# A change to a kernel

A Trainium2 kernel in raw Bass. Each change is traced through the code before it is run; then its result is given, and at the end why.

## The inputs

From the reference program:

~~~python
kernel_name = 'mk_decoder_postln_d4_seqx_r8_f91a09'
~~~

The reference program's inputs, by name, type and shape:

~~~text
x: float32 [16, 128, 256]
ctx_2048: float32 [16, 128, 256]
mask_BxS2_bk0: bool [16, 128]
L0_attn_Wq: float32 [256, 256]
L0_attn_Wk: float32 [256, 256]
L0_attn_Wv: float32 [256, 256]
L0_attn_Wo: float32 [256, 256]
L0_ffn_router_w: float32 [256, 16]
L0_ffn_router_b: float32 [16]
L0_ffn_expert_w: float32 [256, 256]
L0_ffn_expert_b: float32 [256]
L1_attn_w_qkvz: float32 [6144, 256]
L1_attn_w_ba: float32 [32, 256]
L1_attn_conv_w: float32 [4096, 4]
L1_attn_dt_bias: float32 [16]
L1_attn_A_log: float32 [16]
L1_attn_norm_weight: float32 [128]
L1_attn_w_out: float32 [256, 2048]
L1_xattn_time_decay: float32 [256]
L1_xattn_time_first: float32 [256]
L1_ffn_gate_w: float32 [16, 256]
L1_ffn_w_gate: float32 [16, 256, 176]
L1_ffn_w_up: float32 [16, 256, 176]
L1_ffn_w_down: float32 [16, 176, 256]
L1_ffn_sw_gate: float32 [256, 352]
L1_ffn_sw_up: float32 [256, 352]
L1_ffn_sw_down: float32 [352, 256]
L2_attn_wq: float32 [2048, 256]
L2_attn_wk: float32 [512, 256]
L2_attn_wv: float32 [512, 256]
L2_attn_wo: float32 [256, 2048]
L2_xattn_W_qkv: float32 [768, 256]
L2_xattn_W_o: float32 [256, 256]
L2_xattn_beta_q: float32 []
L2_xattn_beta_k: float32 []
L2_xattn_gate: float32 []
L2_xattn_log_tau: float32 []
L2_ffn_w_gate_up: float32 [1408, 256]
L2_ffn_w_down: float32 [256, 704]
L3_attn_w_qkv: float32 [256, 768]
L3_attn_b_qkv: float32 [768]
L3_attn_w_out: float32 [256, 256]
L3_attn_b_out: float32 [256]
L3_xattn_Wh: float32 [2, 128, 128]
L3_xattn_wg_w: float32 [256, 256]
L3_xattn_wo_w: float32 [256, 256]
L3_xattn_gn_gamma: float32 [256]
L3_xattn_gn_beta: float32 [256]
L3_ffn_w1: float32 [1024, 256]
L3_ffn_w2: float32 [256, 1024]
~~~

## The kernel

This version passes the check below. Parts that the changes do not touch are left out, as marked.

~~~python
from contextlib import ExitStack
import math
import numpy as np
import concourse.bass as bass
from concourse import mybir
F32 = mybir.dt.float32
BF16 = mybir.dt.bfloat16
U32 = mybir.dt.uint32
I32 = mybir.dt.int32
U8 = mybir.dt.uint8
ALU = mybir.AluOpType
ACT = mybir.ActivationFunctionType
AX = mybir.AxisListType
B, S, D = 16, 128, 256
DC = D // 128
TOK = B * S
GROUP = 4
NEG = -1.0e30
class Shared:
    def __init__(self, nc, ctx, dram):
        self.nc, self.dram = nc, dram
        self.turn_next = True
        def sb(name, shape, dt=F32):
            return ctx.enter_context(nc.sbuf_tensor(name, shape, dt))
# ... lines 25 to 28 left out
        self.ident = sb("ident", [128, 128])
        self.identb = sb("identb", [128, 128], BF16)
        self.ones = sb("ones", [128, 128])
# ... lines 32 to 35 left out
        self.scratch = sb("ln_scratch", [128, 1])
# ... lines 37 to 40 left out
def hold(ctx, g, sublayer):
# ... lines 42 to 53 left out
    if sublayer is layer1_moe:
        second = ctx.enter_context(g.nc.sbuf_tensor("more_weights_ahead", [128, 6144], F32))
# ... lines 56 to 59 left out
class Layer:
# ... lines 61 to 70 left out
    def sb(self, name, shape, dt=F32):
        return self.ctx.enter_context(self.nc.sbuf_tensor(f"{self.name}_{name}", shape, dt))
# ... lines 73 to 123 left out
def dve_moments(v, g, s, t0, t1):
    V = g.nc.vector
    for t in range(t0, t1):
        v.wait_ge(s["ln_stats"], t + 1)
        V.bn_aggr(g.moments[:, t, :], g.stats[:, t, :]).then_inc(s["ln_mean"], 1)
    v.wait_ge(s["ln_mean"], t1)
    V.tensor_scalar(g.rstd[:, t0:t1], g.moments[:, t0:t1, 1], 1e-5, None, ALU.add).then_inc(s["ln_var"], 1)
# ... lines 131 to 136 left out
def act_sqrt(act, g, s, t0, t1, part):
    act.wait_ge(s["ln_var"], part)
    g.nc.scalar.activation(g.rstd[:, t0:t1], g.rstd[:, t0:t1], ACT.Sqrt).then_inc(s["ln_sqrt"], 1)
def dve_invert(v, g, s, t0, t1, part):
    v.wait_ge(s["ln_sqrt"], part)
    g.nc.vector.reciprocal(g.rstd[:, t0:t1], g.rstd[:, t0:t1]).then_inc(s["ln_inverted"], 1)
    v.wait_ge(s["ln_inverted"], part)
def dve_apply(v, g, s, t0, t1):
    for t in range(t0, t1):
        g.nc.vector.tensor_scalar(g.x[:, t, :], g.x[:, t, :], g.moments[:, t, 0:1], g.rstd[:, t:t + 1],
                                  ALU.subtract, ALU.mult).then_inc(s["ln_out"], 1)
HEADS, HD = 16, 16
PAIR = 2
def per_tile(L, name, shape, dt=F32):
# ... lines 151 to 155 left out
def narrow_attention(nc, g, name, rotary):
    HALF_HEADS = HEADS // 2
    RING = 4
    EARLY = 12
    with Layer(nc, name) as L:
# ... lines 161 to 179 left out
        probs = L.sb("probs", [128, HEADS, 128])
        probsT = L.sb("probsT", [128, HEADS, 128])
# ... lines 182 to 188 left out
        def half_banks(h):
            return by_head(ps[:, 2 * h:2 * h + 2, :])
        def heads(t, h):
            return t[:, h * HALF_HEADS:(h + 1) * HALF_HEADS, :]
# ... lines 193 to 226 left out
        def _(act):
# ... lines 228 to 247 left out
            def probs_moved(i, h):
                act.wait_ge(s["probs_turned"], 2 * i + h + 1)
                A(heads(probsT, h), half_banks(h), ACT.Copy).then_inc(s["probs_out"], 1)
# ... lines 251 to 286 left out
        def _(v):
# ... lines 288 to 310 left out
            def normalise(i):
                v.wait_ge(s["back"], i + 1)
                V.reciprocal(sums[:], tokens_back[:, :, HD]).then_inc(s["inverted"], 1)
                v.wait_ge(s["inverted"], i + 1)
                V.tensor_tensor(o[:].rearrange("p (q n) e -> p n q e", n=4), tokens_back[:, :, 0:HD].rearrange("p (n q) e -> p n q e", n=4),
                                bc(sums[:].rearrange("p (n q) -> p n q", n=4), 3, HD), ALU.mult).then_inc(s["normed"], 1)
# ... lines 317 to 323 left out
                V.tensor_tensor(g.x[:, i, :], ps[:, 7, D:2 * D], g.x[:, i, :], ALU.add).then_inc(s["added"], 1)
# ... lines 325 to 365 left out
        def _(pe):
            mm_, turn = nc.tensor.matmul, nc.tensor.transpose
# ... lines 368 to 400 left out
            def turn_probs(i, h):
                pe.wait_ge(s["exped"], 2 * i + h + 1)
                for k in range(HALF_HEADS):
                    mm = turn(half_banks(h)[:, k, :], heads(probs, h)[:, k, :], g.ident[:])
                mm.then_inc(s["probs_turned"], 1)
# ... lines 406 to 472 left out
def layer0_cross(nc, g):
    QUADS = B // GROUP
    EARLY = 12
    with Layer(nc, "l0x") as L:
# ... lines 477 to 479 left out
        probs = L.sb("probs", [128, B, 128])
        probsT = L.sb("probsT", [128, B, 128])
# ... lines 482 to 502 left out
        def _(pe):
# ... lines 504 to 509 left out
            def turn_probs(q):
                pe.wait_ge(s["exped"], q + 1)
                for i in range(q * GROUP, (q + 1) * GROUP):
                    mm = nc.tensor.transpose(ps[:, 2 + q, i % 4 * 128:(i % 4 + 1) * 128], probs[:, i, :], g.ident[:])
                mm.then_inc(s["probs_turned"], 1)
# ... lines 515 to 534 left out
        def _(v):
            V = nc.vector
            def masked(q):
                v.wait_ge(s["scores"], q + 1)
                V.tensor_tensor(sc[:, quad(q), :], ps[:, 2 + q, :].rearrange("p (b n) -> p b n", b=GROUP), cap[:, quad(q), :], ALU.min).then_inc(s["masked"], 1)
# ... lines 540 to 542 left out
                V.tensor_scalar(rowmax[:, quad(q)], rowmax[:, quad(q)], -(D ** -0.5), None, ALU.mult).then_inc(s["lowered"], 1)
# ... lines 544 to 578 left out
        def _(act):
# ... lines 580 to 585 left out
            def probs_moved(q):
                act.wait_ge(s["probs_turned"], q + 1)
                A(probsT[:, quad(q), :], ps[:, 2 + q, :].rearrange("p (b n) -> p b n", b=GROUP), ACT.Copy).then_inc(s["probs_out"], 1)
# ... lines 589 to 604 left out
def layer0_ffn(nc, g):
    SEGS = 8
    LONG = TOK // SEGS
    with Layer(nc, "l0f") as L:
# ... lines 609 to 636 left out
        EARLY = B // 2
# ... lines 638 to 654 left out
        def _(pool):
            nc.gpsimd.memset(zeros[:], 0.0).then_inc(s["zeroed"], 1)
            for n in range(B // 2):
                pool.wait_ge(s["expert_out"], n + 1)
                now = y[:, 2 * n:2 * n + 2, :]
# ... lines 660 to 778 left out
                V.scalar_tensor_tensor(g.x[:, i, :], y[:, i, :], wt[:, at:at + 1], g.x[:, i, :], ALU.mult, ALU.add).then_inc(s["added"], 1)
# ... lines 780 to 809 left out
KH, VH = 8, 16
CONV = 4
QKV = 2 * KH + VH
HALF = VH // 2
ROUNDS = 2 * KH
NB = B // 2
BLK = 16
PITCH = BLK * BLK + BLK
def layer1_delta(nc, g):
    with Layer(nc, "l1a") as L:
# ... lines 820 to 847 left out
        rs = L.sb("rs", [128, VH])
# ... lines 849 to 874 left out
        def heads(t, half):
            return t[:, half * HALF:(half + 1) * HALF, :]
# ... lines 877 to 983 left out
        def _(pe):
# ... lines 985 to 1069 left out
            def round_(i):
                more = i + 1 < ROUNDS
# ... lines 1072 to 1191 left out
        def _(act):
            A = nc.scalar.activation
            def tap(i, u):
# ... lines 1195 to 1198 left out
                now = projected(i, u).rearrange("p (b n) -> p b n", n=S)
# ... lines 1200 to 1235 left out
            def round_(i):
                more = i + 1 < ROUNDS
# ... lines 1238 to 1314 left out
            for h in range(2):
                now = slice(HALF * h, HALF * h + HALF)
# ... lines 1317 to 1325 left out
        def _(v):
# ... lines 1327 to 1373 left out
            def normalise(i, u):
                v.wait_ge(s["norm_in"], 16 * i + 16)
                V.scalar_tensor_tensor(conv[:, u, :], conv[:, u, :], (1.0, 128 ** -0.5)[u], sq[:, u, :], ALU.mult,
                                       ALU.mult).then_inc(s["kq_normed"], 1)
# ... lines 1378 to 1454 left out
            def scale_gated(i, h):
                v.wait_ge(s["g_rs"], i + 1)
                V.tensor_tensor(heads(go, h), heads(go, h), bc(rs[:, HALF * h:HALF * h + HALF], 2, 128), ALU.mult).then_inc(s["normed"], 1)
# ... lines 1458 to 1460 left out
                V.tensor_tensor(t, unit(h).rearrange("p (b n) -> p b n", n=D), t, ALU.add).then_inc(s["added"], 1)
# ... lines 1462 to 1464 left out
            def round_(i):
                more = i + 1 < ROUNDS
# ... lines 1467 to 1499 left out
                for h in range(2):
                    v.wait_ge(s["xT2_made"], 2 * i + h + 1)
                    V.tensor_tensor(heads(xT2, h), half_out(3, h), heads(xT1, h), ALU.add).then_inc(s["xT2_out"], 1)
# ... lines 1503 to 1525 left out
            def layer_norm(half, apply_now):
                done = (NB + 2) * half
                batches = range(NB * half, NB * half + NB)
                now = slice(NB * half, NB * half + NB)
# ... lines 1530 to 1533 left out
                V.tensor_scalar(g.rstd[:, now], g.moments[:, now, 1], 1e-5, None, ALU.add).then_inc(s["ln_mean"], 1)
                v.wait_ge(s["ln_sqrt"], half + 1)
                V.reciprocal(g.rstd[:, now], g.rstd[:, now]).then_inc(s["ln_mean"], 1)
# ... lines 1537 to 1548 left out
            for h in range(2):
                now = rs[:, HALF * h:HALF * h + HALF]
                v.wait_ge(s["g_rs"], ROUNDS + h)
                V.reciprocal(now, now).then_inc(s["g_inverted"], 1)
                v.wait_ge(s["g_inverted"], h + 1)
                V.tensor_tensor(heads(go, h), heads(go, h), bc(now, 2, 128), ALU.mult).then_inc(s["normed"], 1)
# ... lines 1555 to 1559 left out
def layer1_wkv(nc, g):
    with Layer(nc, "l1x") as L:
# ... lines 1562 to 1573 left out
        s = L.sem_set("wh_loaded squared square_out made parcelled sent0 sent1 sent2 sent3 loaded next_loaded zeroed sums_cleared wd_loaded exped slopes_made knots_made slopes chain top_made fresh_arg keep_arg new_arg old_arg fresh_made keep_made new_made old_made "
# ... lines 1575 to 1579 left out
        EARLY = B // 2
# ... lines 1581 to 1646 left out
        def _(act):
# ... lines 1648 to 1660 left out
            A(td[:], td[:], ACT.Exp).then_inc(s["exped"], 1)
# ... lines 1662 to 1665 left out
            for c in range(DC):
                act.wait_ge(s["fresh_arg"], c + 1)
                A(fresh[:], fresh[:], ACT.Exp).then_inc(s["fresh_made"], 1)
                act.wait_ge(s["keep_arg"], c + 1)
                A(keep[:], keep[:], ACT.Exp, scale=-1.0).then_inc(s["keep_made"], 1)
# ... lines 1671 to 1676 left out
                A(new[:, c], new[:, c], ACT.Exp, scale=-1.0).then_inc(s["new_made"], 1)
                act.wait_ge(s["old_arg"], c + 1)
                A(old[:, c], old[:, c], ACT.Exp, scale=-1.0).then_inc(s["old_made"], 1)
# ... lines 1680 to 1686 left out
                for h in range(2):
                    act.wait_ge(s["den_ln"], 2 * c + h + 1)
                    A(piece(den, h), piece(den, h), ACT.Exp, scale=-1.0).then_inc(s["den_inverted"], 1)
# ... lines 1690 to 1697 left out
        def _(v):
# ... lines 1699 to 1705 left out
            now = slice(1, TOK + 1)
            def find_gap(c):
# ... lines 1708 to 1710 left out
                V.tensor_tensor_scan(top[:, now], decay[:], k, 0.0, ALU.add, ALU.max).then_inc(s["top_made"], 1)
# ... lines 1712 to 1718 left out
            def scans(c):
# ... lines 1720 to 1722 left out
                V.tensor_tensor_scan(bb[:, now], keep[:], fresh[:], 0.0, ALU.mult, ALU.add).then_inc(s["b_scanned"], 1)
                v.wait_ge(s["fv_made"], c + 1)
                V.tensor_tensor_scan(aa[:, now], keep[:], fv[:], 0.0, ALU.mult, ALU.add).then_inc(s["a_scanned"], 1)
# ... lines 1726 to 1731 left out
                V.tensor_tensor(x4, x4, ps[:, 2 + n % QUADS, :].rearrange("p (t e) -> p t e", t=GROUP), ALU.add).then_inc(s["added"], 1)
            v.wait_ge(s["exped"], 1)
# ... lines 1734 to 1784 left out
def layer1_moe(nc, g):
    QUADS = B // GROUP
    CHUNKS = (128, 128, SHARED - 256)
    SLOT_HI, SLOT_LO = 8, 16
    RING = 8
    EARLY = 12
    BATCH = EXPERTS // 4
    with Layer(nc, "l1f") as L:
# ... lines 1793 to 1811 left out
        before = L.sb("before", [128, EXPERTS, B + 1], BF16)
# ... lines 1813 to 1829 left out
        spare = ye[:].rearrange("p e n -> p (e n)").bitcast(BF16)
        hot_lo = spare[:, 0:4096].rearrange("p (t n) -> p t n", t=B)
        hot_hi = spare[:, 4096:6144].rearrange("p (t n) -> p t n", t=B)
        hot_p = spare[:, 6144:8192].rearrange("p (t n) -> p t n", t=B)
# ... lines 1834 to 1840 left out
        s = L.sem_set("next_loaded swd_loaded tabled score_padded taken_padded restart_ones restart_made oneb_made zeroed "
                      "logits logits_out logits_turned chain exped taken_made scanned counted hi_made lo_made tokens_made "
# ... lines 1843 to 1852 left out
        def _(sp):
# ... lines 1854 to 1857 left out
            for n in range(4):
                e = slice(n * BATCH, (n + 1) * BATCH)
# ... lines 1860 to 1870 left out
            for q in range(QUADS):
                t = slice(q * GROUP, (q + 1) * GROUP)
# ... lines 1873 to 1909 left out
        def _(pe):
# ... lines 1911 to 1915 left out
            for t in range(4):
                mm = nc.tensor.transpose(ps[:, 7, t * 128:(t + 1) * 128], lgT[:, t * 128:(t + 1) * 128], g.ident[:])
# ... lines 1918 to 1957 left out
            def turn_rows(e):
# ... lines 1959 to 1961 left out
                for c in range(DC):
                    mm = nc.tensor.transpose(ps[:, 6 + e % 2, c * 128:(c + 1) * 128], xe[:, e % RING, c * 128:(c + 1) * 128], g.ident[:])
# ... lines 1964 to 1976 left out
            def turn_mid(e):
# ... lines 1978 to 1980 left out
                nc.tensor.transpose(ps[:, 2 + e % 2, 0:128], mid[:, e % 2, 0:128], g.ident[:])
                nc.tensor.transpose(ps[0:INNER - 128, 2 + e % 2, 128:256], mid[:, e % 2, 128:INNER], g.ident[:]).then_inc(s["ex_mid_turned"], 1)
# ... lines 1983 to 2008 left out
        def _(act):
# ... lines 2010 to 2017 left out
            A(score[:, :, 0:EXPERTS], score[:, :, 0:EXPERTS], ACT.Exp).then_inc(s["exped"], 1)
            shared_silu(0)
            shared_silu(1)
            for n in range(QUADS):
                t = slice(n * GROUP, (n + 1) * GROUP)
# ... lines 2023 to 2051 left out
            A(g.scratch[:], g.ones[:, 0:1], ACT.Sqrt)
            act.wait_ge(s["ln_var"], 1)
            A(g.rstd[:, 0:EARLY], g.rstd[:, 0:EARLY], ACT.Sqrt).then_inc(s["ln_sqrt"], 1)
            act.wait_ge(s["ln_var"], 2)
            A(g.rstd[:, EARLY:B], g.rstd[:, EARLY:B], ACT.Sqrt).then_inc(s["ln_sqrt"], 1)
            act_turn_x(act, g, s["x_turned"], s["x_turned_out"])
        @block.vector
        def _(v):
# ... lines 2060 to 2076 left out
            v.wait_ge(s["exped"], 1)
# ... lines 2078 to 2105 left out
            for n in range(QUADS):
                t = slice(n * GROUP, (n + 1) * GROUP)
# ... lines 2108 to 2111 left out
            def shared_mid(n):
                q, k = n // 3, n % 3
                now = smidT[0:CHUNKS[k], q % 2, k, :]
                v.wait_ge(s["sh_silu"], n + 1)
                V.tensor_tensor(now, now, ps[0:CHUNKS[k], n % 2 * 2 + 1, :], ALU.mult).then_inc(s["sh_mid"], 1)
# ... lines 2117 to 2132 left out
            for e in range(EXPERTS):
                v.wait_ge(s["ex_silu"], e + 1)
                now = mid[:, e % 2, :]
                V.tensor_tensor(now, now, ps[:, e % 2, INNER:2 * INNER], ALU.mult).then_inc(s["ex_mid"], 1)
# ... lines 2137 to 2140 left out
            def add_shared(q):
                for m in (2 * q, 2 * q + 1):
                    v.wait_ge(s["sh_down"], m + 1)
                    now = g.x[:, 2 * m:2 * m + 2, :]
                    V.tensor_tensor(now, now, ps[:, 4 + m % 2, :].rearrange("p (t n) -> p t n", t=2), ALU.add).then_inc(s["sh_done"], 1)
            def add_routed(q):
                t = slice(q * GROUP, (q + 1) * GROUP)
# ... lines 2148 to 2156 left out
            def normalise(t0, t1, part):
                v.wait_ge(s["ln_sqrt"], part)
                link(V.reciprocal(g.rstd[:, t0:t1], g.rstd[:, t0:t1]))
                for t in range(t0, t1):
                    V.tensor_scalar(g.x[:, t, :], g.x[:, t, :], g.moments[:, t, 0:1], g.rstd[:, t:t + 1],
                                    ALU.subtract, ALU.mult).then_inc(s["ln_out"], 1)
# ... lines 2163 to 2185 left out
            normalise(0, 8, 1)
# ... lines 2187 to 2189 left out
            normalise(8, EARLY, 1)
            normalise(EARLY, B, 2)
KV = 4
CLIP, CONTEXTS = 54, 3
def layer2_both(nc, g):
    with Layer(nc, "l2a") as L:
# ... lines 2196 to 2205 left out
        masked = L.sb("masked", [128, HEADS, 128])
        probs = L.sb("probs", [128, HEADS, 128])
        probsT = L.sb("probsT", [128, HEADS, 128])
# ... lines 2209 to 2215 left out
        sx = L.sb("sx", [128, 128])
        work = [L.sb(f"work{n}", [128, 128]) for n in range(2)]
        best = L.sb("best", [128, 8])
        negmax = L.sb("negmax", [128, 1])
        px = L.sb("px", [128, 128])
# ... lines 2221 to 2228 stand in the diff
                      "ln_stats ln_mean ln_var ln_sqrt ln_inverted ln_out")
# ... lines 2230 to 2235 stand in the diff
        inverse = L.sb("inverse", [128, 1408])
        scales = L.sb("scales", [128, 2, 11])
        matrices = [(wt, part, (wt.up, D)[part - 1], (D, wt.inner)[part - 1]) for wt in g.quantised for part in (1, 2)]
        rounds = (CLIP + 7) // 8
        block = L.block()
        def half_banks(h):
            return by_head(ps[:, 2 * h:2 * h + 2, :])
        def heads(t, h):
            return t[:, h * HALF_HEADS:(h + 1) * HALF_HEADS, :]
        def chunked(wt, part):
            return DC if part == 1 else len(wt.chunks)
        def tile(j):
            return slice(j * 128, (j + 1) * 128)
# ... lines 2249 to 2268 left out
        def _(pool):
            for j in range(B):
                if j >= CONTEXTS:
                    pool.wait_ge(s["read_x"], j - CONTEXTS + 1)
                nc.gpsimd.dma_start(ctx[:, j % CONTEXTS, :], g.dram["ctx"][:, j * D:(j + 1) * D]).then_inc(s[f"ctx_in{j % CONTEXTS}"], 16)
        @block.scalar
        def _(act):
# ... lines 2276 to 2278 left out
            def kv_out(i):
                act.wait_ge(s["keys"], i + 1)
# ... lines 2281 to 2285 left out
            def queries_out(i, q):
                act.wait_ge(s["queries"], i * 4 + q + 1)
                A(qT[:, SHARE * q:SHARE * q + SHARE, :].rearrange("p h n -> p (h n)"), ps[:, 4 + q % 2, :], ACT.Copy).then_inc(s["q_out"], 1)
            def exps(i, h):
                act.wait_ge(s["lowered"], i * 2 + (h + 1))
# ... lines 2291 to 2299 stand in the diff
            def scores_x_out(j):
                act.wait_ge(s["sx_made"], j + 1)
                if j == 0:
                    act.wait_ge(s["coef_made"], 1)
                else:
                    act.wait_ge(s["kept_x"], j)
                A(sx[:], ps[:, 7, 256:384], ACT.Identity, scale=coef[:, 0:1]).then_inc(s["sx_out"], 1)
            def exps_x(j):
                act.wait_ge(s["maxed_x"], j + 1)
                if j:
                    act.wait_ge(s["px_turned"], j)
                A(px[:], sx[:], ACT.Exp, bias=negmax[:, 0:1]).then_inc(s["exped_x"], 1)
            def probs_x_out(j):
                act.wait_ge(s["px_turned"], j + 1)
                A(pxT[:], ps[:, 7, 384:512], ACT.Copy).then_inc(s["px_out"], 1)
            def read_x_out(j):
                act.wait_ge(s["read_x"], j + 1)
                A(ox[:].rearrange("p c n -> p (c n)"), ps[:, 7, 0:256], ACT.Copy).then_inc(s["ox_out"], 1)
            def x_out(j):
                act.wait_ge(s["x_turned"], j + 1)
                A(g.xT[:, :, tile(j)], ps[:, 7, 0:256].rearrange("p (c n) -> p c n", c=DC), ACT.Copy).then_inc(s["xT_out"], 1)
            def queries_x_out(j):
                act.wait_ge(s["qx_made"], j + 1)
                A(qx[:].rearrange("p c n -> p (c n)"), ps[:, 7, 0:256], ACT.Copy).then_inc(s["qx_out"], 1)
            def root_x(j):
                act.wait_ge(s["x_var"], j + 1)
# ... lines 2326 to 2372 stand in the diff
            for q in range(4):
                queries_out(0, q)
            for i in range(STEPS):
                step(i)
            act_sqrt(act, g, s, 0, EARLY, 1)
            act_sqrt(act, g, s, EARLY, B, 2)
        @block.vector
        def _(v):
            V = nc.vector
            count = [0]
            def link(ins):
                count[0] += 1
                ins.then_inc(s["chain_x"], 1)
                v.wait_ge(s["chain_x"], count[0])
            def shift(i, h):
                mx = rowmax[:, h * HALF_HEADS:(h + 1) * HALF_HEADS]
                v.wait_ge(s["scores"], i * 2 + (h + 1))
                V.tensor_tensor(heads(masked, h), half_banks(h), bc(maskf[:], 1, HALF_HEADS), ALU.add).then_inc(s["masked"], 1)
                v.wait_ge(s["masked"], i * 2 + (h + 1))
                V.tensor_reduce(mx, heads(masked, h), AX.X, ALU.max).then_inc(s["maxed"], 1)
                v.wait_ge(s["maxed"], i * 2 + (h + 1))
                V.tensor_scalar(mx, mx, -(128 ** -0.5), None, ALU.mult).then_inc(s["lowered"], 1)
            def normalise(i, h):
                rs = rsum[:, h * HALF_HEADS:(h + 1) * HALF_HEADS]
                v.wait_ge(s["exped"], i * 2 + (h + 1))
                V.tensor_scalar(rs, rs, 1e-9, None, ALU.max).then_inc(s["rs"], 1)
                v.wait_ge(s["rs"], i * 4 + (2 * h + 1))
# ... lines 2400 to 2405 stand in the diff
                v.wait_ge(s["added"], j + 1)
                V.bn_stats(g.stats[:, j, :], g.x[:, j, :]).then_inc(s["x_stats"], 1)
                v.wait_ge(s["x_stats"], j + 1)
                V.bn_aggr(g.moments[:, j, :], g.stats[:, j, :]).then_inc(s["x_mean"], 1)
# ... lines 2410 to 2417 left out
            def select(j):
                v.wait_ge(s["sx_out"], j + 1)
                cur = sx
                for k in range(rounds):
                    link(V.max(best[:], cur[:]))
                    if k == 0:
                        V.tensor_scalar(negmax[:], best[:, 0:1], -1.0, None, ALU.mult).then_inc(s["maxed_x"], 1)
                    if k < rounds - 1:
                        link(V.match_replace(work[k % 2][:], best[:], cur[:], -3.0e38))
                        cur = work[k % 2]
                at = CLIP - 1 - 8 * (rounds - 1)
                v.wait_ge(s["exped_x"], j + 1)
                V.scalar_tensor_tensor(px[:], sx[:], best[:, at:at + 1], px[:], ALU.is_ge, ALU.mult, accum_out=sumx[:, 0:1]).then_inc(s["kept_x"], 1)
                v.wait_ge(s["kept_x"], j + 1)
                V.reciprocal(sumx[:], sumx[:]).then_inc(s["inverted_x"], 1)
                v.wait_ge(s["inverted_x"], j + 1)
                V.tensor_scalar(px[:], px[:], sumx[:, 0:1], None, ALU.mult).then_inc(s["normed_x"], 1)
# ... lines 2435 to 2482 left out
            def step(i):
                if i < B:
                    if i:
                        v.wait_ge(s["pv"], i * 2)
                    v.wait_ge(s["v_out"], i + 1)
# ... lines 2488 to 2507 stand in the diff
            dve_invert(v, g, s, 0, EARLY, 1)
            dve_apply(v, g, s, 0, EARLY)
            step(B + 2)
            dve_moments(v, g, s, EARLY, B)
            dve_invert(v, g, s, EARLY, B, 2)
            dve_apply(v, g, s, EARLY, B)
        @block.tensor
        def _(pe):
            mm_, turn = nc.tensor.matmul, nc.tensor.transpose
            def project_kv(i):
# ... lines 2518 to 2520 left out
                mm.then_inc(s["keys"], 1)
# ... lines 2522 to 2525 left out
            def project_q(i, q):
# ... lines 2527 to 2535 left out
                mm.then_inc(s["queries"], 1)
            def scores(i, h):
                pe.wait_ge(s["k_out"], i + 1)
                pe.wait_ge(s["q_out"], i * 4 + 2 * h + 2)
                for q in (2 * h, 2 * h + 1):
# ... lines 2541 to 2554 stand in the diff
                mm.then_inc(s["pv"], 1)
            def output(j):
                pe.wait_ge(s["o_out"], j * 2 + 2)
                if j:
# ... lines 2559 to 2564 left out
            def scores_x(j):
                pe.wait_ge(s["qx_out"], j + 1)
                for c in range(DC):
                    mm = mm_(ps[:, 7, 256:384], qx[:, c, :], g.memT[:, c, tile(j)], start=c == 0, stop=c == 1)
                mm.then_inc(s["sx_made"], 1)
            def turn_probs_x(j):
                pe.wait_ge(s["normed_x"], j + 1)
                pe.wait_ge(s["sx_out"], min(j + 2, B))
                turn(ps[:, 7, 384:512], px[:], g.ident[:]).then_inc(s["px_turned"], 1)
            def read_x(j):
                pe.wait_ge(s["px_out"], j + 1)
                pe.wait_ge(s[f"ctx_in{j % CONTEXTS}"], 16 * (j // CONTEXTS + 1))
                for c in range(DC):
                    mm = mm_(ps[:, 7, c * 128:(c + 1) * 128], ctx[:, j % CONTEXTS, c * 128:(c + 1) * 128], pxT[:], start=True, stop=True)
                mm.then_inc(s["read_x"], 1)
            def output_x(j):
                if j == 0:
                    pe.wait_ge(s["wox_loaded"], 16)
                pe.wait_ge(s["ox_out"], j + 1)
                pe.wait_ge(s["added"], min(j + 3, B))
                if j >= EARLY:
                    pe.wait_ge(s["added_x"], j)
                for c in range(DC):
                    mm = mm_(ps[:, 6, D:2 * D], ox[:, c, :], wox[:, c, :], start=c == 0, stop=c == 1)
                mm.then_inc(s["out_x"], 1)
            def turn_x(j):
                pe.wait_ge(s["x_fresh"], j + 1)
# ... lines 2592 to 2598 stand in the diff
            def queries_x(j):
                if j == 0:
                    pe.wait_ge(s["next_loaded"], 32)
                pe.wait_ge(s["xT_out"], j + 1)
                for m in range(DC):
                    for c in range(DC):
                        mm = mm_(ps[:, 7, m * 128:(m + 1) * 128], wqx[:, c, m * 128:(m + 1) * 128], g.xT[:, c, tile(j)], start=c == 0, stop=c == 1)
# ... lines 2606 to 2645 stand in the diff
                project_q(0, q)
            pe.wait_ge(s["w_loaded"], 16)
            for i in range(STEPS):
                step(i)
class Quantised:
    def __init__(self, nc, ctx, name, inner, halves):
        self.name, self.inner, self.up, self.ternary = name, inner, inner * halves, halves == 1
        self.chunks = [min(128, inner - k) for k in range(0, inner, 128)]
        def sb(part, shape, dt=F32):
            return ctx.enter_context(nc.sbuf_tensor(f"{name}_{part}", shape, dt))
# ... lines 2656 to 2664 left out
def quantised_ffn(nc, g, wt):
# ... lines 2666 to 2669 left out
    EARLY = 12
    with Layer(nc, wt.name) as L:
# ... lines 2672 to 2717 left out
                P.tensor_tensor(g.x[:, i, :], g.x[:, i, :], back[i % 2][:], ALU.add).then_inc(s["added"], 1)
# ... lines 2719 to 2763 left out
        def _(act):
# ... lines 2765 to 2781 left out
            A(g.scratch[:], g.ones[:, 0:1], curve)
# ... lines 2783 to 2788 left out
            for i in range(B):
# ... lines 2790 to 2800 left out
                if i + 2 == B:
                    A(g.scratch[:], g.ones[:, 0:1], ACT.Sqrt)
                if i + 1 == B:
                    act.wait_ge(s["ln_var"], 1)
                    A(g.rstd[:, 0:EARLY], g.rstd[:, 0:EARLY], ACT.Sqrt).then_inc(s["ln_sqrt"], 1)
# ... lines 2806 to 2813 left out
            A(g.rstd[:, EARLY:B], g.rstd[:, EARLY:B], ACT.Sqrt).then_inc(s["ln_sqrt"], 1)
            act_turn_x(act, g, s["x_turned"], s["x_turned_out"], first=DC * 2)
        @block.vector
        def _(v):
# ... lines 2818 to 2866 left out
            def normalise(t0, t1):
                for t in range(t0, t1):
                    V.tensor_scalar(g.x[:, t, :], g.x[:, t, :], g.moments[:, t, 0:1], g.rstd[:, t:t + 1],
                                    ALU.subtract, ALU.mult).then_inc(s["ln_out"], 1)
# ... lines 2871 to 2885 left out
            normalise(0, GROUP)
            scale_down(B - 1)
            normalise(GROUP, EARLY)
# ... lines 2889 to 2892 left out
            normalise(EARLY, B)
RH = 2
def layer3_attention(nc, g):
    HALF_HEADS = HEADS // 2
    RING = 4
    QUADS = B // GROUP
    EARLY = 12
    TILES = 4
    with Layer(nc, "l3a") as L:
# ... lines 2902 to 2916 left out
        probs = L.sb("probs", [128, HEADS, 128])
        probsT = L.sb("probsT", [128, HEADS, 128])
        rowmax = L.sb("rowmax", [128, HEADS])
        s = L.sem_set("loaded wo_loaded shifts_made ones_made mask_made biased qk_proj qk_out v_proj v_out "
                      "scores filled maxed shifted exped probs_turned probs_out pv wide_out back inverted normed "
                      "o_turned o_out out added ln_stats ln_mean ln_var ln_sqrt ln_inverted ln_out x_turned x_turned_out")
# ... lines 2923 to 2927 left out
        def half_banks(h):
            return by_head(ps[:, 2 * h:2 * h + 2, :])
        def heads(t, h):
            return t[:, h * HALF_HEADS:(h + 1) * HALF_HEADS, :]
# ... lines 2932 to 2945 left out
        def _(act):
            A = nc.scalar.activation
            def qk_moved(n):
                act.wait_ge(s["qk_proj"], n + 1)
                now, m = n // TILES % 2, n % TILES // 2
                if n % 2 == 0:
                    A(qT[now][:, m, :], ps[:, qk_bank(n), :], ACT.Identity, bias=shifts[:, m:m + 1]).then_inc(s["qk_out"], 1)
                else:
                    for odd in range(2):
                        ins = A(kT[now][:, m, odd, :], ps[:, qk_bank(n), :], ACT.Identity, bias=k_shift[:, m, odd:odd + 1],
                                scale=parity[:, odd:odd + 1])
                    ins.then_inc(s["qk_out"], 1)
            def exps(i, h):
                act.wait_ge(s["shifted"], 2 * i + h + 1)
                A(heads(probs, h), heads(shifted, h), ACT.Exp, scale=HD ** -0.5).then_inc(s["exped"], 1)
            def probs_moved(i, n):
                act.wait_ge(s["probs_turned"], 4 * i + n + 1)
                A(probsT[:, 4 * n:4 * n + 4, :].rearrange("p q n -> p (q n)"), ps[:, 4, :], ACT.Copy).then_inc(s["probs_out"], 1)
            def wide_moved(i):
                act.wait_ge(s["pv"], i + 1)
                A(wideT[:], ps[:, 6, :].rearrange("p (q n) -> p q n", n=128), ACT.Copy).then_inc(s["wide_out"], 1)
            def output_moved(i):
                act.wait_ge(s["o_turned"], i + 1)
                A(oT[:], ps[:, 7, 0:D].rearrange("p (c n) -> p c n", c=DC), ACT.Copy).then_inc(s["o_out"], 1)
# ... lines 2970 to 2972 left out
            for i in range(B):
                more = i + GROUP < B
                if i:
                    probs_moved(i - 1, 2)
                if more:
                    qk_moved(TILES + i)
                if i:
                    probs_moved(i - 1, 3)
# ... lines 2981 to 2985 left out
                probs_moved(i, 0)
                exps(i, 1)
                probs_moved(i, 1)
            probs_moved(B - 1, 2)
            output_moved(B - 2)
            probs_moved(B - 1, 3)
            wide_moved(B - 1)
            A(g.scratch[:], g.ones[:, 0:1], ACT.Sqrt)
            act.wait_ge(s["ln_var"], 1)
            A(g.rstd[:, 0:EARLY], g.rstd[:, 0:EARLY], ACT.Sqrt).then_inc(s["ln_sqrt"], 1)
# ... lines 2996 to 2998 left out
            A(g.rstd[:, EARLY:B], g.rstd[:, EARLY:B], ACT.Sqrt).then_inc(s["ln_sqrt"], 1)
            act_turn_x(act, g, s["x_turned"], s["x_turned_out"], first=DC * 2)
        @block.vector
        def _(v):
# ... lines 3003 to 3007 left out
            def normalise(i):
                v.wait_ge(s["back"], i + 1)
                V.reciprocal(sums[:], tokens_back[:, :, HD]).then_inc(s["inverted"], 1)
                v.wait_ge(s["inverted"], i + 1)
                V.tensor_tensor(o[:], tokens_back[:, :, 0:HD], bc(sums[:], 2, HD), ALU.mult).then_inc(s["normed"], 1)
# ... lines 3013 to 3016 left out
                V.tensor_tensor(g.x[:, i, :], ps[:, 7, D:2 * D], g.x[:, i, :], ALU.add).then_inc(s["added"], 1)
                dve_stats(v, g, i, (s["added"], i + 1), s["ln_stats"])
            def fill_future(i, h):
                v.wait_ge(s["scores"], i + 1)
                V.tensor_tensor(heads(shifted, h), half_banks(h), bc(fill[:], 1, HALF_HEADS), ALU.max).then_inc(s["filled"], 1)
            def shift(i, h):
                mx, sh, at = rowmax[:, h * HALF_HEADS:(h + 1) * HALF_HEADS], heads(shifted, h), 2 * i + h + 1
# ... lines 3024 to 3046 left out
            for i in range(B):
                if i:
                    v.wait_ge(s["exped"], 2 * i)
# ... lines 3050 to 3053 left out
                if i:
                    normalise(i - 1)
# ... lines 3056 to 3070 left out
        def _(pe):
            mm_, turn = nc.tensor.matmul, nc.tensor.transpose
# ... lines 3073 to 3089 left out
            def scores(i):
# ... lines 3091 to 3095 left out
                now = slice(i % GROUP * 128, (i % GROUP + 1) * 128)
# ... lines 3097 to 3103 left out
            def turn_probs(i, n):
                pe.wait_ge(s["exped"], 2 * i + n // 2 + 1)
                if i or n:
                    pe.wait_ge(s["probs_out"], 4 * i + n)
                else:
                    pe.wait_ge(s["qk_out"], TILES)
                for q in range(4):
                    mm = turn(ps[:, 4, q * 128:(q + 1) * 128], probs[:, 4 * n + q, :], g.ident[:])
                mm.then_inc(s["probs_turned"], 1)
            def values(i, h):
                pe.wait_ge(s["probs_out"], 4 * i + 2 * h + 2)
                if i:
                    pe.wait_ge(s["normed"], i)
# ... lines 3117 to 3120 left out
                if h == 1:
                    mm.then_inc(s["pv"], 1)
# ... lines 3123 to 3127 left out
            def turn_output(i):
                pe.wait_ge(s["normed"], i + 1)
# ... lines 3130 to 3135 left out
            def output(i):
                if i == 0:
                    pe.wait_ge(s["wo_loaded"], 16)
                pe.wait_ge(s["o_out"], i + 1)
# ... lines 3140 to 3150 left out
            for i in range(B):
                more = i + GROUP < B
# ... lines 3153 to 3182 left out
def layer3_retention(nc, g):
    QUADS = B // GROUP
    EARLY = 12
    with Layer(nc, "l3x") as L:
# ... lines 3187 to 3190 left out
        keys = g.memT
# ... lines 3192 to 3284 left out
        def _(act):
# ... lines 3286 to 3295 left out
            def group_sqrt(q):
                act.wait_ge(s["gn_var"], q + 1)
                A(rstd[:, q * GROUP:(q + 1) * GROUP], rstd[:, q * GROUP:(q + 1) * GROUP], ACT.Sqrt).then_inc(s["gn_sqrt"], 1)
# ... lines 3299 to 3320 left out
            A(g.rstd[:, 0:EARLY], g.rstd[:, 0:EARLY], ACT.Sqrt).then_inc(s["ln_sqrt"], 1)
            act.wait_ge(s["ln_var"], 2)
            A(g.rstd[:, EARLY:B], g.rstd[:, EARLY:B], ACT.Sqrt).then_inc(s["ln_sqrt"], 1)
            act_turn_x(act, g, s["x_turned"], s["x_turned_out"])
        @block.vector
        def _(v):
# ... lines 3327 to 3361 left out
                    V.tensor_tensor(g.x[:, i, :], ps[:, 4 + i // 2 % 2, i % 2 * D:(i % 2 + 1) * D], g.x[:, i, :], ALU.add).then_inc(s["added"], 1)
# ... lines 3363 to 3369 left out
            def normalise(t0, t1, part):
                v.wait_ge(s["ln_sqrt"], part)
                V.reciprocal(g.rstd[:, t0:t1], g.rstd[:, t0:t1]).then_inc(s["ln_inverted"], 1)
                v.wait_ge(s["ln_inverted"], part)
                for t in range(t0, t1):
                    V.tensor_scalar(g.x[:, t, :], g.x[:, t, :], g.moments[:, t, 0:1], g.rstd[:, t:t + 1],
                                    ALU.subtract, ALU.mult).then_inc(s["ln_out"], 1)
# ... lines 3377 to 3454 left out
def layouts(a):
# ... lines 3456 to 3480 left out
    for name, first, second in (("l2f", "L2_ffn_w_gate_up", "L2_ffn_w_down"), ("l3f", "L3_ffn_w1", "L3_ffn_w2")):
# ... lines 3482 to 3490 left out
    heads = a["L1_attn_w_qkvz"].reshape(KH, 6, 128, D)
# ... lines 3492 to 3525 left out
~~~

## The check

Each version is built for the chip and then run in the instruction-level simulator with its race detector on. The run must end, and the outputs must be finite and agree with the reference within bounds. A version can fail by a data race, a semaphore race, a deadlock, NaN or inf, wrong values, a read of memory that it has not written, or a refusal by the build. The simulator fills memory that was never written with NaN and refuses most reads of bytes that still belong to an earlier tile.

## Change 1, to the kernel above

~~~diff
--- before.py
+++ after.py
@@ -2221,8 +2221,9 @@
         pxT = L.sb("pxT", [128, 128])
         sumx = L.sb("sumx", [128, 1])
         ox = L.sb("ox", [128, DC, 128])
+        spare = L.sb("spare", [128, 1])
         s = L.sem_set("loaded w_loaded next_loaded wox_loaded staged queries keys values q_out k_out v_out vals_moved scores maxed "
-                      "masked lowered exped rs normed probs_turned probs_out pv o_out out added "
+                      "masked lowered exped rs normed cleared probs_turned pv o_out out added "
                       "wr_loaded w_summed w_floored w_scaled w_spread wt_loaded w_rows w_divided w_rounded w_quantised "
                       "knobs_exp coef_chain coef_made ctx_in0 ctx_in1 ctx_in2 x_stats x_mean x_var x_sqrt x_inverted x_fresh x_turned xT_out "
                       "qx_made qx_out sx_made sx_out chain_x maxed_x exped_x kept_x inverted_x normed_x px_turned px_out read_x ox_out out_x added_x "
@@ -2230,6 +2231,7 @@
         ps = g.ps
         HALF_HEADS = HEADS // 2
         SHARE = HEADS // KV
+        WINDOWED = ((0, 0), (1, 0), (1, 1), (2, 0), (2, 1), (2, 2), (3, 0), (3, 2), (3, 3))
         STEPS = B + 3
         EARLY = B - 2
         staged = g.mem[:].rearrange("p b d -> p (b d)")
@@ -2291,9 +2293,6 @@
                 for k in range(h * HALF_HEADS, (h + 1) * HALF_HEADS):
                     ins = A(probs[:, k, :], masked[:, k, :], ACT.Exp, bias=rowmax[:, k:k + 1], scale=128 ** -0.5, accum_out=rsum[:, k:k + 1])
                 ins.then_inc(s["exped"], 1)
-            def probs_moved(i, h):
-                act.wait_ge(s["probs_turned"], i * 2 + (h + 1))
-                A(heads(probsT, h), half_banks(h), ACT.Copy).then_inc(s["probs_out"], 1)
             def attended(i, h):
                 act.wait_ge(s["pv"], i * 2 + (h + 1))
                 A(heads(oT, h), half_banks(h), ACT.Copy).then_inc(s["o_out"], 1)
@@ -2326,47 +2325,44 @@
                 A(g.rstd[:, j:j + 1], g.rstd[:, j:j + 1], ACT.Sqrt).then_inc(s["x_sqrt"], 1)
             def step(i):
                 now, more = i < B, i + 1 < B
+                second, third = 2 <= i < B + 2, i >= 3
                 if more:
                     stage(i + 1)
-                if 2 <= i < B + 2:
-                    scores_x_out(i - 2)
+                if second:
+                    x_out(i - 2)
                 if now:
                     exps(i, 0)
+                if third:
+                    exps_x(i - 3)
                 if more:
                     kv_out(i + 1)
-                if i >= 3:
-                    probs_x_out(i - 3)
                 if now:
                     exps(i, 1)
                 if i == 0:
                     act.wait_ge(s["next_loaded"], 32)
                     A(ex[:, 2:3], knobs[:, 2:3], ACT.Exp, scale=-1.0).then_inc(s["knobs_exp"], 1)
                     A(ex[:, 3:4], knobs[:, 3:4], ACT.Exp).then_inc(s["knobs_exp"], 1)
-                if 1 <= i <= B:
-                    A(g.scratch[:], g.ones[:, 0:1], ACT.Sqrt)
-                if i >= 3:
-                    read_x_out(i - 3)
-                if 1 <= i <= B:
-                    root_x(i - 1)
+                if second:
+                    queries_x_out(i - 2)
+                    scores_x_out(i - 2)
                 if more:
                     queries_out(i + 1, 0)
                     queries_out(i + 1, 1)
-                if now:
-                    probs_moved(i, 0)
-                if 2 <= i < B + 2:
-                    exps_x(i - 2)
+                if 1 <= i <= B:
+                    A(g.scratch[:], g.ones[:, 0:1], ACT.Sqrt)
+                if third:
+                    probs_x_out(i - 3)
                 if more:
                     queries_out(i + 1, 2)
+                if 1 <= i <= B:
+                    root_x(i - 1)
+                if third:
+                    read_x_out(i - 3)
+                if more:
                     queries_out(i + 1, 3)
                 if now:
-                    probs_moved(i, 1)
-                if 1 <= i <= B:
-                    x_out(i - 1)
-                if now:
+                    A(spare[:], g.ones[:, 0:1], ACT.Exp)
                     attended(i, 0)
-                if 1 <= i <= B:
-                    queries_x_out(i - 1)
-                if now:
                     attended(i, 1)
             stage(0)
             kv_out(0)
@@ -2400,6 +2396,12 @@
                 V.reciprocal(rs, rs).then_inc(s["rs"], 1)
                 v.wait_ge(s["rs"], i * 4 + (2 * h + 2))
                 V.tensor_tensor(heads(probs, h), heads(probs, h), bc(rs, 2, 128), ALU.mult).then_inc(s["normed"], 1)
+            def turn_probs(i, h):
+                v.wait_ge(s["normed"], i * 2 + (h + 1))
+                for a, b in WINDOWED:
+                    queries, keys = slice(32 * a, 32 * a + 32), slice(32 * b, 32 * b + 32)
+                    ins = V.transpose(heads(probsT, h)[keys, :, queries], heads(probs, h)[queries, :, keys])
+                ins.then_inc(s["probs_turned"], 1)
             def add(j):
                 v.wait_ge(s["out"], j + 1)
                 V.tensor_tensor(g.x[:, j, :], ps[:, 6, 0:D], g.x[:, j, :], ALU.add).then_inc(s["added"], 1)
@@ -2488,20 +2490,27 @@
                     V.tensor_copy(vals[:], ready[:]).then_inc(s["vals_moved"], 1)
                     for h in range(2):
                         shift(i, h)
-                    for h in range(2):
-                        normalise(i, h)
                 if i == 0:
                     make_coef()
+                if i >= 3:
+                    select(i - 3)
+                if i < B:
+                    normalise(i, 0)
+                    turn_probs(i, 0)
                 if 1 <= i <= B:
                     add(i - 1)
+                if i < B:
+                    normalise(i, 1)
+                    turn_probs(i, 1)
+                if 1 <= i <= B:
                     freshen(i - 1)
-                if 2 <= i < B + 2:
-                    select(i - 2)
                 if i >= 3:
                     add_x(i - 3)
                 if 1 <= i <= 3 * len(matrices):
                     (weight_scales, weight_divided, weight_rounded)[(i - 1) % 3]((i - 1) // 3)
+            V.memset(probsT[:], 0.0).then_inc(s["cleared"], 1)
             v.wait_ge(s["loaded"], 16)
+            v.wait_ge(s["cleared"], 1)
             for i in range(B + 2):
                 step(i)
             dve_moments(v, g, s, 0, EARLY)
@@ -2541,14 +2550,9 @@
                     for k in range(4):
                         mm = mm_(ps[:, q, k * 128:(k + 1) * 128], qT[:, 4 * q + k, :], kT[:, (4 * q + k) // SHARE, :], start=True, stop=True)
                 mm.then_inc(s["scores"], 1)
-            def turn_probs(i, h):
-                pe.wait_ge(s["normed"], i * 2 + (h + 1))
-                for k in range(HALF_HEADS):
-                    mm = turn(half_banks(h)[:, k, :], heads(probs, h)[:, k, :], g.ident[:])
-                mm.then_inc(s["probs_turned"], 1)
             def attend(i, h):
                 pe.wait_ge(s["vals_moved"], i + 1)
-                pe.wait_ge(s["probs_out"], i * 2 + (h + 1))
+                pe.wait_ge(s["probs_turned"], i * 2 + (h + 1))
                 for k in range(0, HALF_HEADS, SHARE):
                     kv = (h * HALF_HEADS + k) // SHARE
                     mm = mm_(half_banks(h)[:, k:k + SHARE, :], vals[:, kv, :], probsT[:, kv * SHARE:(kv + 1) * SHARE, :], start=True, stop=True)
@@ -2592,7 +2596,7 @@
                 if j >= 2:
                     pe.wait_ge(s["ox_out"], j - 1)
                 elif j == 1:
-                    pe.wait_ge(s["qx_out"], j)
+                    pe.wait_ge(s["sx_out"], j)
                 for c in range(DC):
                     mm = turn(ps[:, 7, c * 128:(c + 1) * 128], g.x[:, j, c * 128:(c + 1) * 128], g.ident[:])
                 mm.then_inc(s["x_turned"], 1)
@@ -2606,40 +2610,37 @@
                 mm.then_inc(s["qx_made"], 1)
             def step(i):
                 now, more = i < B, i + 1 < B
+                second, third = 2 <= i < B + 2, i >= 3
                 if now:
                     for h in range(2):
                         if i:
                             pe.wait_ge(s["o_out"], i * 2 + (h - 1))
                         scores(i, h)
-                if 2 <= i < B + 2:
-                    scores_x(i - 2)
+                if second:
+                    turn_x(i - 2)
                 if more:
                     project_kv(i + 1)
-                if i >= 3:
-                    turn_probs_x(i - 3)
+                if second:
+                    queries_x(i - 2)
                 if 1 <= i <= B:
                     output(i - 1)
-                if i >= 3:
-                    read_x(i - 3)
+                if second:
+                    scores_x(i - 2)
                 if more:
                     project_q(i + 1, 0)
                     project_q(i + 1, 1)
-                if now:
-                    turn_probs(i, 0)
-                if i >= 3:
-                    output_x(i - 3)
+                if third:
+                    turn_probs_x(i - 3)
                 if more:
                     project_q(i + 1, 2)
+                if third:
+                    read_x(i - 3)
+                if more:
                     project_q(i + 1, 3)
-                if now:
-                    turn_probs(i, 1)
-                if 1 <= i <= B:
-                    turn_x(i - 1)
+                if third:
+                    output_x(i - 3)
                 if now:
                     attend(i, 0)
-                if 1 <= i <= B:
-                    queries_x(i - 1)
-                if now:
                     attend(i, 1)
             project_kv(0)
             for q in range(4):
~~~

### Trace

1. The hunks, in order.
- Declarations: adds `spare` [128,1] and semaphore `cleared`, drops `probs_out`, adds the nine-pair table `WINDOWED`.
- Scalar: `probs_moved` removed. `step` is reordered: `x_out` and `queries_x_out` move from i-1 to i-2, `exps_x` moves from i-2 to i-3, and an Exp into `spare` is added.
- Vector: adds `turn_probs(i, h)`, made of 32x32 transposes from `probs` to `probsT`, incrementing `probs_turned`. `select` moves from i-2 to i-3, and `probsT` gets a memset.
- Tensor: `turn_probs` removed, `attend` waits on `probs_turned`, `turn_x(1)` waits on `sx_out`, and `step` is reordered (`turn_x` and `queries_x` at i-2).

2. Is the new transpose legal and shaped right? For (a,b)=(2,1) the input is partitions 64..95, 8 heads, columns 32..63. The output is partitions 32..63, 8 heads, columns 64..95. Both are [32,8,32] in SBUF with one tensor input. The Vector engine transposes 32x32 blocks, so each head's block lands transposed at its mirrored place. There is only one SBUF input, so the rule on inputs in two quadrants does not apply.

3. Which blocks stay zero? The pairs with b > a, and (3,1). `V.memset(probsT[:], 0.0)` increments `cleared`, and `v.wait_ge(s["cleared"], 1)` stands before step 0, so those bytes are written first. Whether (3,1) is wholly masked depends on the lines that build `maskf`, which are left out; this remains undecided.

4. Can `turn_probs(i, 0)` overwrite `probsT` while `attend(i-1, ...)` reads it? Vector step i opens with `v.wait_ge(s["pv"], i * 2)`, which both attends of i-1 must have met. The read after write on `probs` is covered by `v.wait_ge(s["normed"], i * 2 + (h + 1))`. `exps(i+1, h)` rewrites `probs` only after `lowered`, and that increment follows the `pv` wait 2(i+1), itself later than the transposes. These accesses are ordered.

5. Banks 0 to 3: `attend(i, h)` overwrites scores. Its wait `probs_turned` >= 2i+h+1 follows `normed`, `exped`, `lowered` and `masked`, so the read of the scores is over. `scores(i+1, 0)` waits `o_out` >= 2i+1 and `scores(i+1, 1)` waits 2i+2, which matches `attended`. Ordered.

6. Bank 7 in a middle trip, i=5. The Tensor engine runs `turn_x(3)`, `queries_x(3)`, `scores_x(3)`, `turn_probs_x(2)`, `read_x(2)`.
- `turn_x(3)` waits `ox_out` >= 2, so `read_x_out(1)` is done.
- `queries_x(3)` waits `xT_out` 4, and `scores_x(3)` waits `qx_out` 4.
- `turn_probs_x(2)` waits `sx_out` >= min(4,16) = 4, which is `scores_x_out(3)`.
- `read_x(2)` waits `px_out` 3.

For j=1 the preceding bank write is `scores_x(0)`, covered by `sx_out` >= 1. Every handover between the Tensor and Scalar engines has a wait.

7. Buffers of the cross path at i=5. `scores_x_out(3)` waits `kept_x` >= 3, which is `select(2)` in Vector step 5. `select(2)` needs `exped_x` 3, from `exps_x(2)`, earlier in Scalar step 5. `exps_x(2)` needs `maxed_x` 3, from the start of `select(2)`, and `px_turned` 2, from the Tensor engine's step 4. `select(2)` itself needs `sx_out` 3, from Scalar step 4. No cycle appears in a middle trip.

8. Bank 6 at i=5: `output_x(2)` waits `added` >= 5, which is `add(4)` in Vector step 5. Its source `output(4)` is earlier on the Tensor queue. The lines of `output` that guard its first half are left out; `output(i-1)`, `output_x(i-3)` and `add_x(i-3)` keep their step numbers.

9. First trips. In step 0, `make_coef` follows `shift`, and the Scalar engine reaches the `knobs` Exps after `exps(0, 1)`, which needs only `lowered` 2. In step 1, `root_x(0)` waits for `add(0)`, which follows `turn_probs(1, 0)`; that needs `exps(1, 0)`, already earlier on the Scalar queue. In step 2, `x_out(0)` needs `turn_x(0)`, which needs `x_fresh` 1 from Vector step 1. No block.

10. Last trips. B=16, so STEPS=19 and the Scalar and Tensor engines run i=0..18. The Vector engine does not run them as one loop. It has `for i in range(B + 2): step(i)`, that is 0..17, then `dve_moments(v, g, s, 0, EARLY)`, `dve_invert(v, g, s, 0, EARLY, 1)`, `dve_apply`, and only then `step(B + 2)`. Where does `select(15)` fall? The old condition `2 <= i < B + 2` with `select(i - 2)` ran it at i=17, before the tail. The new `if i >= 3: select(i - 3)` gives `select(14)` at i=17 and `select(15)` at i=18, behind `dve_invert`.

11. What does `dve_invert(..., 1)` wait for? `v.wait_ge(s["ln_sqrt"], part)` with part=1. In this function `ln_sqrt` comes from `act_sqrt(act, g, s, 0, EARLY, 1)`, placed after `for i in range(STEPS): step(i)` on the Scalar queue, hence after Scalar step 18. `root_x` increments `x_sqrt`, not `ln_sqrt`, so it gives no help.

12. Can the Scalar engine finish step 18? There `third` is true, so `exps_x(15)` is issued, with `act.wait_ge(s["maxed_x"], 16)`. `maxed_x` rises once per `select`, and `select(0)` to `select(14)` give 15. The sixteenth comes from `select(15)` in Vector step 18. The Vector engine therefore waits for `ln_sqrt` 1, which lies behind `exps_x(15)`, which waits for `maxed_x` 16, which lies behind the Vector's wait. The cycle closes.

13. Does anything on the Tensor engine break it? Its step 18 stands at `turn_probs_x(15)`, waiting `normed_x` >= 16, also from `select(15)`. In the old order that value existed after Vector step 17, so Scalar step 18 could finish and reach `act_sqrt`. No other increment of `maxed_x` is printed.

14. Weighing: steps 2 to 9 show ordered accesses in the printed lines, with the mask coverage of block (3,1) and the lines of `output` that guard its first half unseen. The cycle of steps 10 to 12 holds on every schedule, because each wait sits in program order on its own queue. A mask fault, if there were one, would show only in a run that ends. The forecast is a hang at the end of `layer2_both`, with the Scalar engine at `maxed_x` 16 and the Vector engine at `ln_sqrt` 1.

Verdict before the run: it deadlocks (chance of passing: 3 in 100).

### Result

The version deadlocked.

~~~text
DeadlockException: Deadlock detected!
simulate(): machine quiescent with 17 timeline(s) still parked — deadlock:
  core 0 I-15566: parked on SemWait { wait: SyncWait { sync_type: semaphore, id: 154, ant_name: Some("l2a_maxed_x"), wait_mode: sem_ge_imm, wait_value: Some(16), wait_reg: None }, receive_overhead_ns: 4 }
  core 0 I-17183: parked on SemWait { wait: SyncWait { sync_type: semaphore, id: 168, ant_name: Some("l2a_ln_sqrt"), wait_mode: sem_ge_imm, wait_value: Some(1), wait_reg: None }, receive_overhead_ns: 7 }
  core 0 I-19141: parked on SemWait { wait: SyncWait { sync_type: semaphore, id: 158, ant_name: Some("l2a_normed_x"), wait_mode: sem_ge_imm, wait_value: Some(16), wait_reg: None }, receive_overhead_ns: 12 }
[cut]
~~~

## Trying a fix

Steps 10 to 13 found it: `l2a_maxed_x` 16 is the Scalar wait in `exps_x(15)`, `l2a_ln_sqrt` 1 the Vector wait in `dve_invert`, `l2a_normed_x` 16 the Tensor wait in `turn_probs_x(15)`; the rest of the message is cut. `select(B - 1)` must precede that tail.

~~~diff
--- before.py
+++ after.py
@@ -2493,5 +2493,5 @@
                 if i == 0:
                     make_coef()
-                if i >= 3:
+                if 3 <= i < B + 2:
                     select(i - 3)
                 if i < B:
@@ -2514,4 +2514,5 @@
             for i in range(B + 2):
                 step(i)
+            select(B - 1)
             dve_moments(v, g, s, 0, EARLY)
             dve_invert(v, g, s, 0, EARLY, 1)
~~~

`select(15)` now follows Vector step 17. Its `sx_out` 16 comes from Scalar step 17, and its `exped_x` 16 from `exps_x(15)`, which needs only its first maximum and `px_turned` 15. Scalar step 18 can then end and reach `act_sqrt`, while `add_x(15)` stays in `step(B + 2)`. Each `select` still runs once, so no count changes. The remaining risk is the unseen mask of block (3,1), or a race in left-out lines that the hang hid. Chance of passing: 88 in 100.

The patched version passed the check.

The passing run confirms that the hang is gone and that no race or wrong value showed in the simulator; the patched version was not run on a chip. The patch cures the cycle and keeps the new order of the step. It gives up only the place of the last `select`: `dve_moments(v, g, s, 0, EARLY)` now queues behind it. `select(B - 1)` directly before `dve_invert` would also break the cycle, since the Vector engine got past `dve_moments` in the hung run.

## Why change 1 failed

Each engine meets its waits in program order, as the code sets them out, so no wait may stand on its queue ahead of an increment that it needs, directly or through another engine. Before the change the last `select` stood ahead of the Vector tail, which kept the two waits apart. The Trainium skill's "Debugging Trainium Hangs" lists an unsatisfiable set of semaphore waits among the causes of a kernel hang, so a chip would hang too (not run).

The trace in hindsight. The forecast of the trace was right, by the true cause. Step 10 decided it, and steps 11 to 13 recount correctly.

Step 3 left open the mask on block (3,1), since the lines of `maskf` are left out. The patched version keeps `WINDOWED` and passed, so under this check's inputs the skipped blocks do no harm. Step 8 rested partly on left-out lines of `output`; the passing run showed no race there in the simulator.

To carry over. When a pipelined stage moves one step later, find the step that now holds its last trip on every engine, and check whether a tail of waits has been placed before that step on one queue but after it on another.
